# A change to a kernel

A Trainium2 kernel in raw Bass. Each change is traced through the code before it is run; then its result is given, and at the end why.

## The inputs

From the reference program:

~~~python
kernel_name = 'mk_adaln_ffn_d2_seqx_r4_e2e80c'
~~~

The reference program's inputs, by name, type and shape:

~~~text
x: float32 [32, 64, 1024]
cond_512: float32 [32, 128]
L0_cond_weights: float32 [4, 64, 64, 3]
L0_cond_biases: float32 [4, 64]
L0_cond_mod_w: float32 [4, 64, 128]
L0_cond_mod_b: float32 [4, 64]
L0_ffn_A: float32 [64, 16, 1024]
L0_ffn_B: float32 [64, 1024, 16]
L0_ffn_Wr: float32 [64, 1024]
L1_cond_weights: float32 [4, 64, 64, 3]
L1_cond_biases: float32 [4, 64]
L1_cond_mod_w: float32 [4, 64, 128]
L1_cond_mod_b: float32 [4, 64]
L1_ffn_qweight: int32 [128, 1024]
L1_ffn_scales: float32 [1024, 1]
L1_ffn_zeros: float32 [1024, 1]
L1_ffn_bias: float32 [1024]
~~~

## The kernel

This version passes the check below. Parts that the changes do not touch are left out, as marked.

~~~python
from contextlib import ExitStack
import numpy as np
import concourse.bass as bass
import concourse.mybir as mybir
F32 = mybir.dt.float32
F32R = mybir.dt.float32r
I32 = mybir.dt.int32
ALU = mybir.AluOpType
ACT = mybir.ActivationFunctionType
AX = mybir.AxisListType
class Buffers:
    pass
B, C, D = 32, 64, 1024
# ... lines 14 to 16 left out
H = D // 2
DOWN_PAIRS, R_PAIRS, E_PAIRS = 3, 4, 4
NE, RANK = 64, 16
KR = NE * RANK
GROUPS = ((0, 384), (384, 768), (768, NE + KR))
ONES, QCOLS = 2, 342
KT = D // P
# ... lines 24 to 32 left out
def program(nc, t):
    with ExitStack() as outer:
        def sem(name):
            return outer.enter_context(nc.semaphore(name))
        def tensor(stack, name, shape, dt):
            return stack.enter_context(nc.sbuf_tensor(name, shape, dt))
        conv_ps = [outer.enter_context(nc.psum_tensor(f"conv_ps{i}", [P, 512], F32)) for i in range(2)]
        fold_ps = [outer.enter_context(nc.psum_tensor(f"fold_ps{i}", [P, 512], F32)) for i in range(2)]
        prod_ps = [outer.enter_context(nc.psum_tensor(f"prod_ps{i}", [P, 512], F32)) for i in range(2)]
# ... lines 42 to 54 left out
        S = Buffers()
        S.link = sem("link")
        S.edges_clear = sem("edges_clear")
        S.edges_loaded = sem("edges_loaded")
        S.edges_copied = sem("edges_copied")
        S.ident_ready = sem("ident_ready")
        S.eps_ready = sem("eps_ready")
        S.pool_link = sem("pool_link")
        S.style_loaded, S.taps_loaded, S.cols_loaded = sem("style_loaded"), sem("taps_loaded"), sem("cols_loaded")
        S.w1_loaded, S.f3_loaded, S.w2_loaded = sem("w1_loaded"), sem("f3_loaded"), sem("w2_loaded")
        S.down_loaded, S.up_loaded, S.turn_loaded = sem("down_loaded"), sem("up_loaded"), sem("turn_loaded")
        S.down_blurred, S.up_blurred, S.turn_blurred = sem("down_blurred"), sem("up_blurred"), sem("turn_blurred")
        S.hi = {g: sem(f"hi_{g}") for g in ("w1", "f3", "f2", "turn", "w2", "down")}
        S.lo = {g: sem(f"lo_{g}") for g in ("w1", "f3", "f2", "turn", "w2", "down")}
        S.down_ready = sem("down_ready")
        S.scale3_ready = sem("scale3_ready")
        S.a_hi_ready, S.a_lo_ready = sem("a_hi_ready"), sem("a_lo_ready")
        S.style_done = sem("style_done")
        S.style_sq_ready = sem("style_sq_ready")
        S.style_tab_ready = sem("style_tab_ready")
        S.pads_ready = sem("pads_ready")
        S.squares_done = sem("squares_done")
        S.tables_ready = sem("tables_ready")
        S.inner_done = sem("inner_done")
        S.inner_ready = sem("inner_ready")
        S.root_ready = sem("root_ready")
        S.bias4_ready = sem("bias4_ready")
        S.edge_ready = sem("edge_ready")
        S.edge_done = sem("edge_done")
        S.edges_done = sem("edges_done")
        S.fold3_done = sem("fold3_done")
        S.fold_in_hi = sem("fold_in_hi")
        S.fold_in_ready = sem("fold_in_ready")
        S.fold3_ready = sem("fold3_ready")
        S.fold2_done = sem("fold2_done")
        S.fold3_hi = sem("fold3_hi")
        S.fold2_ready = sem("fold2_ready")
        S.fold2_lo = sem("fold2_lo")
        S.cond_done = sem("cond_done")
        S.cond_out = sem("cond_out")
        S.fold2_hi = sem("fold2_hi")
        S.xin_loaded0 = sem("xin_loaded0")
        S.xin_loaded1 = sem("xin_loaded1")
        S.layer1_done = sem("layer1_done")
        S.xin_hi = sem("xin_hi")
        S.xin_split = sem("xin_split")
        S.cond_ready = sem("cond_ready")
        S.layer1_scaled = sem("layer1_scaled")
        S.layer1_hi = sem("layer1_hi")
        S.layer1_ready = sem("layer1_ready")
        S.turned = sem("turned")
        S.xt_hi = sem("xt_hi")
        S.xt_ready = sem("xt_ready")
        S.x1_ready = sem("x1_ready")
        S.hidden_done = sem("hidden_done")
        S.gated = sem("gated")
        S.gated_turned = sem("gated_turned")
        S.hgt_ready = sem("hgt_ready")
        S.out_done = sem("out_done")
        S.top_max = sem("top_max")
        S.exp_ready = sem("exp_ready")
        S.hgt_hi = sem("hgt_hi")
        S.tail = sem("tail")
        S.res_loaded = sem("res_loaded")
        S.slot_loaded = [sem(f"slot_loaded{k}") for k in range(SLOTS)]
        S.rowsum_read = sem("rowsum_read")
        S.zeros_added = sem("zeros_added")
        S.biased = sem("biased")
        S.y_ready = sem("y_ready")
        S.x1_stored = sem("x1_stored")
        S.quant_loaded = sem("quant_loaded")
        S.consts_loaded = sem("consts_loaded")
        S.ident_clear = sem("ident_clear")
        S.ones_ready = sem("ones_ready")
        S.y_stored = sem("y_stored")
        S.last_stored = sem("last_stored")
        S.quant_ready = sem("quant_ready")
        S.nibble_ready = sem("nibble_ready")
        S.b_hi_ready = sem("b_hi_ready")
        S.b_lo_ready = sem("b_lo_ready")
        S.a_loaded = [sem(f"a_loaded{k}") for k in range(KT)]
        S.b_loaded = [sem(f"b_loaded{k}") for k in range(KT)]
# ... lines 137 to 155 left out
        def setup_inputs(stack, L, s):
            T = lambda n, s: tensor(stack, f"L{L}_{n}", s, F32)
# ... lines 158 to 163 left out
        def setup_kept(stack, L, s):
            T = lambda n, s: tensor(stack, f"L{L}_{n}", s, F32)
            s.cols = T("cols", [P, 2 * LAYERS])
# ... lines 167 to 169 left out
        def setup_down(stack, L, s):
            T = lambda n, s: tensor(stack, f"L{L}_{n}", s, F32)
            s.down_three = T("down_three", [P, 4, C])
            s.down_raw, s.down_sum = T("down_raw", [P, 4, C]), T("down_sum", [P, 2, C])
        def setup_up(stack, L, s):
            T = lambda n, s: tensor(stack, f"L{L}_{n}", s, F32)
# ... lines 176 to 178 left out
        def setup_turn(stack, L, s):
            T = lambda n, s: tensor(stack, f"L{L}_{n}", s, F32)
            s.turn_raw, s.turn_out, s.turn_in = T("turn_raw", [P, 11, C]), T("turn_out", [P, 8, C]), T("turn_in", [P, 8, C])
        def setup_edges(stack, L, s):
            T = lambda n, s, d=F32: tensor(stack, f"L{L}_{n}", s, d)
# ... lines 184 to 194 left out
        mod_b = lambda s, l: s.cols[:, l:l + 1]
        bias_of = lambda s, l: s.cols[:, LAYERS + l:LAYERS + l + 1]
# ... lines 197 to 215 left out
        def edge_copies(v, s, bufs):
            v.wait_ge(S.x1_ready, 2 * NPAIR + 1)
# ... lines 218 to 302 left out
        def blur_turn(pool, L, s):
# ... lines 304 to 310 left out
            for tile, (first, second) in enumerate(TURN_TILES):
                two = slice(first, second + 1, second - first) if second > first else slice(first, second - 1 if second else None, second - first)
# ... lines 313 to 363 left out
        def edge_tensor(pe, L, s, layer):
# ... lines 365 to 369 left out
            if layer == 0:
                last = products(sides(prod_ps[0], 3), (0, 1), tiles(w1_hi), tiles(w1_lo), part(s.edge_hi, 0, 3), part(s.edge_lo, 0, 3))
            elif layer == 1:
                for m in range(2):
                    last = products(sides(prod_ps[m], 2), (2 * m, 2 * m + 1), tiles(s.turn_hi), tiles(s.turn_lo), part(s.edge_hi, 1, 2), part(s.edge_lo, 1, 2))
            elif layer == 2:
                last = products(sides(prod_ps[0], 3), (0, 1), tiles(s.w2_hi), tiles(s.w2_lo), part(s.edge_hi, 2, 3), part(s.edge_lo, 2, 3))
            else:
                for side in range(2):
                    one = lambda w: (lambda i: w[3][:, side, i, :])
                    last = products(prod_ps[1][:, side * B:(side + 1) * B], (2 + side, 1 + side, side), windows(s.down_hi), windows(s.down_lo), one(s.edge_hi), one(s.edge_lo))
            last.then_inc(S.edge_done, 1)
        def edge_vector(v, L, s, step):
            V = nc.vector
            lo_half, hi_half = slice(0, C), slice(C, P)
            def wide(tab, like, rows=slice(0, P)):
# ... lines 386 to 401 left out
            if step == 1:
                v.wait_ge(S.edge_done, 4 * L + 1)
                link(v, V.tensor_tensor(s.scaled[:, :, :, :].rearrange("p s j b -> p (s j) b"), prod_ps[0][:, 0:6 * B].rearrange("p (j b) -> p j b", b=B),
                                        wide(scale1, 6), ALU.mult))
                for side, rows, src, dst in ((0, lo_half, slice(0, 3), slice(0, 3)), (0, hi_half, slice(0, 2), slice(1, 3)),
                                             (1, lo_half, slice(1, 3), slice(0, 2)), (1, hi_half, slice(0, 3), slice(0, 3))):
# ... lines 408 to 410 left out
            if step == 2:
                v.wait_ge(S.edge_done, 4 * L + 2)
                link(v, V.memset(s.edge[2][:, :, :, :], 0.0))
                for m in range(2):
                    four = s.scaled[:, :, 0:2, :]
                    for side in range(2):
                        last = V.tensor_tensor(four[:, side, :, :], prod_ps[m][:, side * 2 * B:(side + 1) * 2 * B].rearrange("p (j b) -> p j b", b=B), wide(scale2, 2), ALU.mult)
                    link(v, last)
                    moves = [((0, lo_half, slice(0, 2), slice(0, 3, 2)), (0, hi_half, slice(0, 1), slice(2, 3)),
                              (1, lo_half, slice(1, 2), slice(1, 2)), (1, hi_half, slice(0, 2), slice(1, 4, 2))),
                             ((0, slice(0, P), slice(0, 2), slice(1, 4, 2)), (1, slice(0, P), slice(0, 2), slice(0, 3, 2)))][m]
# ... lines 422 to 427 left out
            if step == 3:
                v.wait_ge(S.edge_done, 4 * L + 3)
                six = lambda ap: ap[:, :, :, :].rearrange("p s j b -> p (s j) b")
                link(v, V.tensor_tensor(six(s.scaled), prod_ps[0][:, 0:6 * B].rearrange("p (j b) -> p j b", b=B), wide(scale3, 6), ALU.mult))
                link(v, V.tensor_tensor(six(s.edge[3]), six(s.scaled), wide(s.bias3, 6), ALU.add))
                parts(3)
            if step == 4:
                v.wait_ge(S.edge_done, 4 * L + 4)
                link(v, V.tensor_tensor(cond_edge[:, :, :], prod_ps[1][:, 0:2 * B].rearrange("p (s b) -> p s b", s=2), wide(demod_tab[:, 3, :], 2), ALU.mult))
# ... lines 437 to 440 left out
        def conv_buffers(b):
            T = lambda n, s, d=F32R: tensor(outer, n, s, d)
# ... lines 443 to 451 left out
        def level_buffers(conv, L):
            b = Buffers()
            b.first_sample = B * L
            b.x_hi, b.x_lo, b.h_hi, b.h_lo = conv.x_hi, conv.x_lo, conv.h_hi, conv.h_lo
            b.v_hi, b.v_lo, b.r_hi, b.r_lo, b.e_hi, b.e_lo = conv.v_hi, conv.v_lo, conv.r_hi, conv.r_lo, conv.e_hi, conv.e_lo
            return b
        def act_fold_start(act, c, bufs, first=False):
# ... lines 459 to 471 left out
        def pe_fold3(pe, c, bufs, first=False):
# ... lines 473 to 486 left out
        def act_fold3(act, c, bufs, first=False):
# ... lines 488 to 501 left out
        def pe_fold2(pe, c, bufs, first=False):
            pe.wait_ge(S.fold3_ready, 2 * c + 2)
            if first:
                pe.wait_ge(S.lo["f2"], bufs.first_sample // B + 1)
            if not first or bufs.first_sample:
                pe.wait_ge(S.fold2_hi, 2 * c)
                pe.wait_ge(S.fold2_ready, c)
            for n, (tile, m, block) in enumerate(FOLD2):
                out = fold_ps[1][:, block * P:(block + 2) * P]
                for i, (w, r) in enumerate(((fold2_hi, bufs.r_hi), (fold2_hi, bufs.r_lo), (fold2_lo, bufs.r_hi))):
                    last = nc.tensor.matmul(out, windows(w)(tile), r[:, m:R_PAIRS:2, :, :], start=(n == 0 and i == 0),
                                            stop=(n == len(FOLD2) - 1 and i == 2), skip_group_check=True)
            last.then_inc(S.fold2_done, 1)
        def act_fold2(act, c, bufs, first=False):
            act.wait_ge(S.fold2_done, c + 1)
            if not first or bufs.first_sample:
                act.wait_ge(S.cond_done, 2 * c)
            flat = lambda ap: ap.rearrange("p q a m -> p (q a) m")
            blocks = fold_ps[1][:, :].rearrange("p (q o) -> p q o", o=C)
            hi = bufs.e_hi
            nc.scalar.activation(flat(hi[:, :, :, 0:C]), blocks, ACT.Identity).then_inc(S.fold2_hi, 1)
            act.wait_ge(S.fold2_hi, 2 * c + 1)
            nc.scalar.activation(flat(hi[0:C, :, :, C:P]), flat(hi[C:P, :, :, 0:C]).bitcast(F32), ACT.Identity)
            nc.scalar.activation(flat(hi[C:P, 0:E_PAIRS - 1, :, C:P]), flat(hi[0:C, 1:E_PAIRS, :, 0:C]).bitcast(F32), ACT.Identity).then_inc(S.fold2_hi, 1)
        def dve_fold2(v, c, bufs):
            flat = lambda ap: ap.rearrange("p q a m -> p (q a) m")
            blocks = fold_ps[1][:, :].rearrange("p (q o) -> p q o", o=C)
            v.wait_ge(S.fold2_hi, 2 * c + 1)
            lo = bufs.e_lo
            low(flat(lo[:, :, :, 0:C]), blocks, flat(bufs.e_hi[:, :, :, 0:C])).then_inc(S.fold2_lo, 1)
            v.wait_ge(S.fold2_lo, c + 1)
            nc.vector.tensor_copy(flat(lo[0:C, :, :, C:P]), flat(lo[C:P, :, :, 0:C]).bitcast(F32))
            nc.vector.tensor_copy(flat(lo[C:P, 0:E_PAIRS - 1, :, C:P]), flat(lo[0:C, 1:E_PAIRS, :, 0:C]).bitcast(F32)).then_inc(S.fold2_ready, 1)
        def act_split(act, c, a, bufs, first=False):
# ... lines 536 to 542 left out
        def dve_split(v, c, a, bufs, first=False):
# ... lines 544 to 551 left out
        def pe_layer1(pe, c, a, bufs, first=False):
# ... lines 553 to 556 left out
                pe.wait_ge(S.cond_out, 2 * c + a - 1)
            cut = lambda w: (lambda i: w[a][:, i:i + H])
            products(conv_ps[a][:, :], (0, 1), tiles(w1_hi), tiles(w1_lo), cut(bufs.x_hi), cut(bufs.x_lo)).then_inc(S.layer1_done, 1)
        def act_layer1(act, c, a, bufs):
            act.wait_ge(S.layer1_done, 2 * c + a + 1)
            act.nop(nofuse=True)
            ps, hi = conv_ps[a], bufs.h_hi[a]
            nc.scalar.activation(ps[:, :], ps[:, :], ACT.Identity, bias=at(bias1, c, a, bufs), scale=at(scale1, c, a, bufs)).then_inc(S.layer1_scaled, 1)
            act.wait_ge(S.layer1_scaled, 2 * c + a + 1)
            nc.scalar.activation(hi[0:C, 1:H + 1], ps[0:C, :], ACT.Identity)
            nc.scalar.activation(hi[C:P, 2:H + 2], ps[C:P, :], ACT.Identity).then_inc(S.layer1_hi, 1)
        def dve_layer1(v, c, a, bufs):
            v.wait_ge(S.layer1_hi, 2 * c + a + 1)
            low(bufs.h_lo[a][0:C, 1:H + 1], conv_ps[a][0:C, :], bufs.h_hi[a][0:C, 1:H + 1])
            low(bufs.h_lo[a][C:P, 2:H + 2], conv_ps[a][C:P, :], bufs.h_hi[a][C:P, 2:H + 2]).then_inc(S.layer1_ready, 1)
        def pe_cond(pe, c, a, bufs):
            if a == 0:
                pe.wait_ge(S.fold2_hi, 2 * c + 2)
                pe.wait_ge(S.fold2_ready, c + 1)
            pe.wait_ge(S.layer1_ready, 2 * c + a + 1)
            cut = lambda w: (lambda q: w[a][:, q:q + H])
            products(conv_ps[a][:, :], (3, 2, 1, 0), tiles(bufs.e_hi[:, :, a, :]), tiles(bufs.e_lo[:, :, a, :]), cut(bufs.h_hi), cut(bufs.h_lo)).then_inc(S.cond_done, 1)
        def act_cond(act, c, a, bufs):
            act.wait_ge(S.cond_done, 2 * c + a + 1)
            act.nop(nofuse=True)
            nc.scalar.activation(bufs.cond[:, a, 1:H - 1], conv_ps[a][:, 1:H - 1], ACT.Identity, bias=at(bias4, c, a, bufs),
                                 scale=at(demod_tab[:, LAYERS - 1, :], c, a, bufs)).then_inc(S.cond_out, 1)
        def act_ends(act, c, a, bufs):
            n = 2 * c + a - bufs.first_sample
            ends = cond_edge[:, :, n:n + 1] if isinstance(n, int) else cond_edge[:, :, bass.ds(n, 1)]
            nc.scalar.activation(bufs.cond[:, a, 0:H:H - 1], ends.rearrange("p s u -> p (s u)"), ACT.Identity).then_inc(S.cond_ready, 1)
        def dve_pads(v, bufs):
            for a in range(2):
                for w in (bufs.h_hi[a], bufs.h_lo[a]):
                    nc.vector.memset(w[0:C, 0:1].bitcast(F32), 0.0)
                    nc.vector.memset(w[0:C, H + 1:H + 3].bitcast(F32), 0.0)
                    nc.vector.memset(w[C:P, 0:2].bitcast(F32), 0.0)
                    nc.vector.memset(w[C:P, H + 2:H + 3].bitcast(F32), 0.0)
            for w in (bufs.e_hi, bufs.e_lo):
                nc.vector.memset(w[C:P, E_PAIRS - 1, :, C:P].bitcast(F32), 0.0)
        def pe_turn(pe, f, bufs, packed):
            for a in range(2):
                pe.wait_ge(S.cond_ready, 2 * f + a + 1)
                for j in range(4):
                    cols = slice(j, H, 4) if packed else slice(j * P, (j + 1) * P)
                    last = nc.tensor.transpose(turn_ps[a][:, j * P:(j + 1) * P], bufs.cond[:, a, cols], ident[:, :])
                last.then_inc(S.turned, 1)
        def act_turn(act, f, bufs):
            for a in range(2):
                act.wait_ge(S.turned, 2 * f + a + 1)
                nc.scalar.activation(bufs.xt_hi[:, :, a * C:(a + 1) * C], turn_ps[a][:, :].rearrange("p (k o) -> p k o", k=KT),
                                     ACT.Identity).then_inc(S.xt_hi, 1)
        def dve_turn(v, f, bufs):
            for a in range(2):
                v.wait_ge(S.xt_hi, 2 * f + a + 1)
# ... lines 612 to 626 stand in the diff
            last.then_inc(S.hidden_done, 1)
        def pe_gated_turn(pe, f, bufs):
            for n in range(2):
                pe.wait_ge(S.gated, 3 * f + n + 2)
# ... lines 631 to 642 stand in the diff
            last.then_inc(S.out_done, 1)
        def act_exp(act, f, bufs):
            act.wait_ge(S.top_max, f + 1)
            nc.scalar.activation(bufs.gate_exp[:, :], bufs.scores[:, :], ACT.Exp, bias=bufs.neg_max[:, 0:1]).then_inc(S.exp_ready, 1)
        def act_gated_turn(act, f, bufs):
            for n in range(2):
                act.wait_ge(S.gated_turned, 2 * f + n + 1)
                nc.scalar.activation(bufs.xt_hi[:, 4 * n:4 * n + 4, :], turn_ps[n][:, :].rearrange("p (k o) -> p k o", k=4),
                                     ACT.Identity).then_inc(S.hgt_hi, 1)
        TOP_STEPS = 9
        def dve_route(v, f, bufs):
            V = nc.vector
            n = [0]
            def step(ins):
                n[0] += 1
                ins.then_inc(S.tail, 1)
                v.wait_ge(S.tail, TOP_STEPS * f + n[0])
                v.nop(nofuse=True)
            v.wait_ge(S.hidden_done, 3 * f + 1)
            step(V.tensor_copy(bufs.scores[:, :], hidden_ps[0][:, 0:NE]))
            step(V.max(bufs.top[:, 0:8], bufs.scores[:, :]))
            V.tensor_scalar(bufs.neg_max[:, :], bufs.top[:, 0:1], -1.0, None, ALU.mult).then_inc(S.top_max, 1)
            step(V.match_replace(bufs.rest[:, :], bufs.top[:, 0:8], bufs.scores[:, :], LOWEST))
            step(V.max(bufs.top[:, 8:16], bufs.rest[:, :]))
            step(V.match_replace(bufs.rest2[:, :], bufs.top[:, 8:16], bufs.rest[:, :], LOWEST))
            step(V.tensor_tensor(bufs.chosen[:, :], bufs.rest2[:, :], bufs.scores[:, :], ALU.is_lt))
            v.wait_ge(S.exp_ready, f + 1)
            step(V.tensor_tensor(bufs.gate[:, :], bufs.gate_exp[:, :], bufs.chosen[:, :], ALU.mult))
            step(V.tensor_reduce(bufs.norm[:, 0:1], bufs.gate[:, :], AX.X, ALU.add))
            step(V.reciprocal(bufs.norm[:, 1:2], bufs.norm[:, 0:1]))
            V.tensor_scalar(bufs.norm[:, 2:3], bufs.norm[:, 1:2], LORA_SCALE, None, ALU.mult)
        def dve_gate(v, f, n, bufs):
            v.wait_ge(S.hidden_done, 3 * f + n + 1)
            by_rank = lambda ap: ap.rearrange("p (r k) -> p r k", k=NE)
            first, end = max(GROUPS[n][0], NE), GROUPS[n][1]
            shift = GROUPS[n][0]
            nc.vector.tensor_tensor(by_rank(bufs.gated[:, first - NE:end - NE]), by_rank(hidden_ps[n][:, first - shift:end - shift]),
                                    bufs.gate[:, :].unsqueeze(1).broadcast_to([P, (end - first) // NE, NE]), ALU.mult).then_inc(S.gated, 1)
        def dve_gated_turn(v, f, bufs):
            for n in range(2):
                v.wait_ge(S.hgt_hi, 2 * f + n + 1)
                low(bufs.xt_lo[:, 4 * n:4 * n + 4, :], turn_ps[n][:, :].rearrange("p (k o) -> p k o", k=4),
                    bufs.xt_hi[:, 4 * n:4 * n + 4, :]).then_inc(S.hgt_ready, 1)
        def dve_first_residual(v, f, bufs):
            v.wait_ge(S.res_loaded, 16 * (f + 1))
            for n in range(2):
                cols = slice(n * 512, (n + 1) * 512)
                v.wait_ge(S.out_done, 2 * f + n + 1)
                nc.vector.scalar_tensor_tensor(out=bufs.res[:, cols], in0=prod_ps[n][:, :], scalar=bufs.norm[:, 2:3], in1=bufs.res[:, cols],
                                               op0=ALU.mult, op1=ALU.add).then_inc(S.x1_ready, 1)
        def evicted(f, n=0):
            return 2 * NPAIR + 3 * (f - NPAIR) + n + 1
        def pe_quant(pe, f, n, bufs, apart=False):
            if n == 0:
                pe.wait_ge(S.xt_ready, 2 * f + 2)
            if n == 0 or apart:
                pe.wait_ge(S.x1_ready, evicted(f - 1, n + 1) if apart else evicted(f))
            cols = slice(n * QCOLS, (n + 1) * QCOLS)
            out = (conv_ps[0] if apart and n == 2 else hidden_ps[n])[:, 0:QCOLS]
            for k in range(KT):
                nc.tensor.matmul(out, bufs.xt_hi[:, k, :], bufs.quant[:, k, cols], start=(k == 0), stop=False)
                last = nc.tensor.matmul(out, bufs.xt_lo[:, k, :], bufs.quant[:, k, cols], start=False, stop=(k == KT - 1))
            last.then_inc(S.out_done, 1)
        def dve_second_residual(v, f, bufs, apart=False, last=False):
            g = f - NPAIR
            thirds = [slice(max(n * QCOLS, ONES) - ONES, (n + 1) * QCOLS - ONES) for n in range(3)]
            v.wait_ge(S.biased, g + 1)
            v.wait_ge(S.out_done, evicted(f))
            nc.vector.tensor_scalar(bufs.neg_sum[:, :], hidden_ps[0][:, 0:1], -1.0, None, ALU.mult).then_inc(S.rowsum_read, 1)
            for n, cols in enumerate(thirds):
                ps = conv_ps[0] if apart and n == 2 else hidden_ps[n]
                if n:
                    v.wait_ge(S.out_done, evicted(f, n))
                nc.vector.tensor_tensor(bufs.scaled[:, cols], ps[:, QCOLS - (cols.stop - cols.start):QCOLS], bufs.scales[:, cols], ALU.mult).then_inc(S.x1_ready, 1)
# ... lines 717 to 722 left out
                if last:
                    v.wait_ge(S.x1_ready, evicted(f, n + 1))
                    nc.vector.tensor_tensor(bufs.res[:, cols], bufs.res[:, cols], bufs.scaled[:, cols], ALU.add).then_inc(S.y_ready, 1)
            if not last:
                v.wait_ge(S.zeros_added, g + 1)
                v.wait_ge(S.x1_ready, evicted(f, 3))
                nc.vector.tensor_tensor(bufs.res[:, :], bufs.res[:, :], bufs.scaled[:, :], ALU.add).then_inc(S.y_ready, 1)
        set0, set1 = Buffers(), Buffers()
        conv = Buffers()
        conv_buffers(conv)
        level0 = ExitStack()
        buf0 = level_buffers(conv, 0)
        T0 = lambda n, s, d=F32: tensor(level0, n, s, d)
        buf0.a_hi = T0("a_hi", [P, KT, NE + KR], F32R)
        with ExitStack() as stage:
            a_raw = tensor(stage, "a_raw", [P, KT, NE + KR], F32)
        buf0.a_lo = T0("a_lo", [P, KT, NE + KR], F32R)
        buf0.scores, buf0.rest, buf0.rest2 = T0("scores", [P, NE]), T0("rest", [P, NE]), T0("rest2", [P, NE])
        buf0.chosen = buf0.rest
        buf0.gate_exp, buf0.gate, buf0.top = T0("gate_exp", [P, NE]), T0("gate", [P, NE]), T0("top", [P, 2 * 8])
        buf0.neg_max, buf0.norm = T0("neg_max", [P, 1]), T0("norm", [P, 3])
        buf0.cond = T0("cond0", [P, 2, H])
# ... lines 745 to 748 left out
        buf0.b_hi = T0("b_hi", [P, KT, D], F32R)
# ... lines 750 to 754 left out
        with ExitStack() as stage:
            b_raw = tensor(stage, "b_raw", [P, KT, D], F32)
        buf0.b_lo = T0("b_lo", [P, KT, D], F32R)
        buf0.xt, buf0.res = T0("xt0", [P, KT, 2, P], F32R), T0("res0", [P, D])
        buf0.xt_hi, buf0.xt_lo = buf0.xt[:, :, 0, :], buf0.xt[:, :, 1, :]
        setup_inputs(level0, 1, set1)
        setup_kept(level0, 1, set1)
        buf0.gated = buf0.cond[:, :, :].rearrange("p a h -> p (a h)")
# ... lines 763 to 765 left out
        buf1 = [level_buffers(conv, 1) for _ in range(SLOTS)]
# ... lines 767 to 773 left out
        quant = T1("quant", [P, KT, ONES + D], F32R)
        buf1[0].cond = T1("cond10", [P, 2, H])
        scales, zeros, bias = T1("scales", [P, D]), T1("zeros", [P, D]), T1("bias", [P, D])
        for n, b in enumerate(buf1):
# ... lines 778 to 781 left out
            b.xt_hi, b.xt_lo = T1(f"xt_hi1{n}", [P, KT, P], F32R), T1(f"xt_lo1{n}", [P, KT, P], F32R)
# ... lines 783 to 787 left out
        def act_a(act, first, end):
            act_chunks(act, first, end, S.a_loaded, a_raw, buf0.a_hi, S.a_hi_ready)
        def act_b(act, first, end):
            act_chunks(act, first, end, S.b_loaded, b_raw, buf0.b_hi, S.b_hi_ready)
        def dve_a(v, first, end):
            for k in range(first, end):
                v.wait_ge(S.a_hi_ready, k + 1)
                low(buf0.a_lo[:, k, :], a_raw[:, k, :], buf0.a_hi[:, k, :]).then_inc(S.a_lo_ready, 1)
        def dve_b(v, first, end):
            for k in range(first, end):
                v.wait_ge(S.b_hi_ready, k + 1)
                low(buf0.b_lo[:, k, :], b_raw[:, k, :], buf0.b_hi[:, k, :]).then_inc(S.b_lo_ready, 1)
# ... lines 800 to 817 left out
        def _(sp):
            first_loads(sp, 0, set0)
            sp.dma_start(set0.cols[:, :], t["L0_cols"]).then_inc(S.cols_loaded, 16)
# ... lines 821 to 824 left out
            for k in range(KT):
# ... lines 826 to 833 left out
            for k in range(KT):
# ... lines 835 to 837 left out
            sp.dma_start(set1.cols[:, :], t["L1_cols"]).then_inc(S.cols_loaded, 16)
# ... lines 839 to 849 left out
            sp.wait_ge(S.hidden_done, 3 * NPAIR)
# ... lines 851 to 855 left out
            edge_loads(sp, set1, slice(0, B - 2))
# ... lines 857 to 865 left out
            for n in range(3):
                cols = slice(max(n * QCOLS, ONES) - ONES, (n + 1) * QCOLS - ONES)
                sp.wait_ge(S.y_ready, NPAIR + n)
                sp.dma_start(out_pairs[NPAIR - 1][:, cols], buf1[(END - 1) % SLOTS].res[:, cols]).then_inc(S.last_stored, 16)
            sp.wait_ge(S.last_stored, 48)
        @block.gpsimd
        def _(pool):
# ... lines 873 to 885 left out
            def next_residual(i):
                pool.wait_ge(S.x1_ready, 2 * i + 3)
# ... lines 888 to 898 left out
            pool.wait_ge(S.hidden_done, 3 * NPAIR)
# ... lines 900 to 903 left out
                blurred_lo(pool, 1, set1, group)
            pool.wait_ge(S.x1_ready, 2 * NPAIR + 1)
            pool.dma_start(x_scratch[NPAIR - 1], buf0.res[:, :]).then_inc(S.x1_stored, 16)
            pool.wait_ge(S.x1_stored, 16 * NPAIR)
            pool.wait_ge(S.edges_copied, 1)
            def load_residual(f, slot):
                pool.dma_start(buf1[slot].res[:, :], x_scratch[f - NPAIR]).then_inc(S.slot_loaded[slot], 16)
            def add_bias(slot, loads):
                b = buf1[slot]
                pool.wait_ge(S.slot_loaded[slot], 16 * loads)
                nc.gpsimd.tensor_tensor(b.res[:, :], b.res[:, :], b.bias[:, :], ALU.add).then_inc(S.biased, 1)
            def store_output(f, slot):
                pool.wait_ge(S.y_ready, f - NPAIR + 1)
                pool.dma_start(out_pairs[f - NPAIR], buf1[slot].res[:, :]).then_inc(S.y_stored, 16)
            for f in range(FIRST, FIRST + SLOTS):
                load_residual(f, f % SLOTS)
            pool.wait_ge(S.consts_loaded, 16 * 3)
            pool.wait_ge(S.edges_done, 2)
            add_bias(FIRST % SLOTS, 1)
            with pool.Fori(0, (END - FIRST - 1 - AHEAD) // SLOTS) as n:
                for j in range(SLOTS):
                    f = SLOTS * n + (FIRST + j)
                    slot = (FIRST + j) % SLOTS
                    add_bias((slot + 1) % SLOTS, n + (1 if j + 1 < SLOTS else 2))
                    store_output(f, slot)
                    pool.wait_ge(S.y_stored, 16 * (f - NPAIR) + 16)
                    load_residual(f + SLOTS, slot)
            for f in range(END - 1 - AHEAD, END - 1):
                add_bias((f + 1) % SLOTS, (f + 1 - FIRST) // SLOTS + 1)
                store_output(f, f % SLOTS)
                if f + SLOTS < END:
                    pool.wait_ge(S.y_stored, 16 * (f - NPAIR) + 16)
                    load_residual(f + SLOTS, f % SLOTS)
            pool.wait_ge(S.y_stored, 16 * (NPAIR - 1))
        @block.tensor
        def _(pe):
            style_tensor(pe, 0, set0)
            squares_tensor(pe, 0, set0)
            for a in range(2):
                pe_layer1(pe, 0, a, buf0, True)
            edge_tensor(pe, 0, set0, 0)
            pe_fold3(pe, 0, buf0, True)
            inner_tensor(pe, 0, set0, 0)
            edge_tensor(pe, 0, set0, 1)
            pe_fold2(pe, 0, buf0, True)
            inner_tensor(pe, 0, set0, 1)
            edge_tensor(pe, 0, set0, 2)
            pe_cond(pe, 0, 0, buf0)
            edge_tensor(pe, 0, set0, 3)
            pe_cond(pe, 0, 1, buf0)
            pe.wait_ge(S.ident_ready, 1)
            def first_step(i, first, conv=buf0):
                c = i + 1
                second = conv is not buf0
                pe_layer1(pe, c, 0, conv, second)
# ... lines 959 to 966 stand in the diff
                pe_gated_turn(pe, i, buf0)
# ... lines 968 to 978 stand in the diff
            f = NPAIR - 2
            first_step(f, False)
            style_tensor(pe, 1, set1)
            for n in (1, 2):
                pe_hidden(pe, f, n, buf0)
            first_products(f)
            squares_tensor(pe, 1, set1)
            for n in range(2):
                pe_adapter_out(pe, f, buf0, n)
            slot = lambda f: buf1[f % SLOTS]
            f, c = NPAIR - 1, NPAIR
            first_step(f, False, slot(c))
            inner_tensor(pe, 1, set1, 0)
            for n in (1, 2):
                pe_hidden(pe, f, n, buf0)
            inner_tensor(pe, 1, set1, 1)
            first_products(f, conv=slot(c))
            pe.wait_ge(S.bias4_ready, 2)
            pe_fold3(pe, c + 1, slot(c + 1))
            pe_adapter_out(pe, f, buf0, 0)
            pe_fold2(pe, c + 1, slot(c + 1))
            pe_layer1(pe, c + 1, 0, slot(c + 1))
            pe_adapter_out(pe, f, buf0, 1)
            c = NPAIR + 1
            pe_layer1(pe, c, 1, slot(c))
            pe_fold3(pe, c + 1, slot(c + 1))
            pe_cond(pe, c, 0, slot(c))
            pe_cond(pe, c, 1, slot(c))
            pe.wait_ge(S.x1_ready, 2 * NPAIR + 1)
            edge_tensor(pe, 1, set1, 0)
            c = NPAIR + 2
            pe_fold2(pe, c, slot(c))
            pe_layer1(pe, c, 0, slot(c))
            edge_tensor(pe, 1, set1, 1)
            pe_layer1(pe, c, 1, slot(c))
            pe_fold3(pe, c + 1, slot(c + 1))
            for a in range(2):
                pe_cond(pe, c, a, slot(c))
            i, c = NPAIR, NPAIR + AHEAD
            pe_fold2(pe, c, slot(c))
            pe_layer1(pe, c, 0, slot(c))
            edge_tensor(pe, 1, set1, 2)
            pe_layer1(pe, c, 1, slot(c))
            edge_tensor(pe, 1, set1, 3)
            pe_cond(pe, c, 0, slot(c))
            pe_turn(pe, i, slot(i), True)
            pe_cond(pe, c, 1, slot(c))
            pe.wait_ge(S.quant_ready, KT)
            pe.wait_ge(S.ones_ready, 1)
            for n in range(3):
                pe_quant(pe, i, n, slot(i))
            def second_step(i, bufs, after=None):
                c = i + AHEAD
                pe_layer1(pe, c, 0, bufs)
                pe.wait_ge(S.x1_ready, evicted(i))
# ... lines 1034 to 1037 left out
                pe_fold2(pe, c, bufs)
# ... lines 1039 to 1041 left out
                if after:
                    pe.wait_ge(S.x1_ready, evicted(i, 3))
# ... lines 1044 to 1059 left out
            pe_turn(pe, f + 2, slot(f + 2), True)
            pe_quant(pe, f + 1, 1, slot(f + 1), True)
            pe_quant(pe, f + 1, 2, slot(f + 1), True)
            for n in range(3):
                pe_quant(pe, f + 2, n, slot(f + 2), True)
        @block.scalar
        def _(act):
            def edge_tiles(L, s):
                act.wait_ge(S.turn_blurred, L + 1)
                tile_hi(L, s, "turn")
                act.wait_ge(S.w2_loaded, 16 * (L + 1))
                tile_hi(L, s, "w2")
                tile_hi(L, s, "down")
            def ready(L):
                act.wait_ge(S.bias4_ready, L + 1)
                act.wait_ge(S.edges_done, L + 1)
            def split(c, bufs, first=False):
                for a in range(2):
                    act_split(act, c, a, bufs, first)
            nc.scalar.preload_act_table(ACT.Sqrt)
            act.wait_ge(S.w1_loaded, 16)
            tile_hi(0, set0, "w1")
            act.wait_ge(S.pads_ready, 1)
            split(0, buf0, True)
            act.wait_ge(S.f3_loaded, 16)
            tile_hi(0, set0, "f3")
            act_root(act, 0, set0)
            act_down(act, 0, set0)
            act.wait_ge(S.up_blurred, 1)
            tile_hi(0, set0, "f2")
            act_fold_start(act, 0, buf0, True)
            edge_tiles(0, set0)
            act.wait_ge(S.tables_ready, 1)
            act_layer1(act, 0, 0, buf0)
            act_fold3(act, 0, buf0, True)
            act_layer1(act, 0, 1, buf0)
            act_a(act, 0, 1)
            act_fold2(act, 0, buf0, True)
            split(1, buf0)
            act_a(act, 1, 5)
            ready(0)
            act_cond(act, 0, 0, buf0)
            act_ends(act, 0, 0, buf0)
            act_a(act, 5, 7)
            act_cond(act, 0, 1, buf0)
            act_ends(act, 0, 1, buf0)
            nc.scalar.preload_act_table(ACT.Exp)
            def first_step(i, first, conv=buf0):
                c = i + 1
                second = conv is not buf0
                act_turn(act, i, buf0)
                if first:
                    act_a(act, 7, KT)
                act_layer1(act, c, 0, conv)
                act_fold3(act, c, conv, second)
# ... lines 1115 to 1124 stand in the diff
                first_step(i, first)
                act_gated_turn(act, i, buf0)
                for a in range(2):
                    act_cond(act, c, a, buf0)
                    act_ends(act, c, a, buf0)
                split(c + 1, buf0)
            first_pair(0, True)
            with act.Fori(1, NPAIR - 2) as i:
                first_pair(i)
            f, c = NPAIR - 2, NPAIR - 1
            act_fold_start(act, c, buf0)
            first_step(f, False)
            act.wait_ge(S.w1_loaded, 32)
            tile_hi(1, set1, "w1")
            act.wait_ge(S.f3_loaded, 32)
            tile_hi(1, set1, "f3")
            act_gated_turn(act, f, buf0)
            for a in range(2):
                act_cond(act, c, a, buf0)
                act_ends(act, c, a, buf0)
            split(NPAIR, buf1[NPAIR % SLOTS], True)
            act_root(act, 1, set1)
            act_down(act, 1, set1)
            act.wait_ge(S.up_blurred, 2)
            tile_hi(1, set1, "f2")
            nc.scalar.preload_act_table(ACT.Exp)
            slot = lambda f: buf1[f % SLOTS]
            f, c = NPAIR - 1, NPAIR
            act_fold_start(act, c, slot(c), True)
            act.wait_ge(S.tables_ready, 2)
            first_step(f, False, slot(c))
            act_fold_start(act, c + 1, slot(c + 1))
            act_gated_turn(act, f, buf0)
            act.wait_ge(S.bias4_ready, 2)
            for a in range(2):
                act_cond(act, c, a, slot(c))
            c = NPAIR + 1
            split(c, slot(c))
            act_fold3(act, c, slot(c))
            edge_tiles(1, set1)
            act_nibbles(act, 0, 4)
            act_fold2(act, c, slot(c))
            act_fold_start(act, c + 1, slot(c + 1))
            act_layer1(act, c, 0, slot(c))
            act_nibbles(act, 4, 6)
            act_layer1(act, c, 1, slot(c))
            act_fold3(act, c + 1, slot(c + 1))
            split(c + 1, slot(c + 1))
            act_cond(act, c, 0, slot(c))
            act.wait_ge(S.edges_copied, 1)
            act_nibbles(act, 6, KT)
            act_cond(act, c, 1, slot(c))
            c = NPAIR + 2
            act_fold_start(act, c + 1, slot(c + 1))
            act_fold2(act, c, slot(c))
# ... lines 1180 to 1186 left out
            act_fold2(act, c, slot(c))
# ... lines 1188 to 1200 left out
            def second_step(i, bufs, last=False):
                c = i + AHEAD
                act_turn(act, i, bufs)
                act_layer1(act, c, 0, bufs)
                act_fold3(act, c, bufs)
                act_layer1(act, c, 1, bufs)
                act_fold2(act, c, bufs)
                if not last:
                    split(c + 1, bufs)
                    act_fold_start(act, c + 1, bufs)
                for a in range(2):
                    act_cond(act, c, a, bufs)
                    act_ends(act, c, a, bufs)
                    if last and a == 0:
                        act_turn(act, i + 1, slot(i + 1))
            loops = (END - FIRST - 1 - AHEAD) // SLOTS
            with act.Fori(0, loops - 1) as n:
                for j in range(SLOTS):
                    second_step(SLOTS * n + (FIRST + 1 + j), buf1[(FIRST + 1 + j) % SLOTS])
            for j in range(SLOTS):
                f = FIRST + 1 + SLOTS * (loops - 1) + j
                second_step(f, slot(f), last=(j == SLOTS - 1))
            for f in range(END - AHEAD + 1, END):
                act_turn(act, f, slot(f))
        @block.vector
        def _(v):
            v.sem_inc(S.x1_ready, 1)
            v.sem_inc(S.rowsum_read, 1)
            for a in range(2):
                nc.vector.memset(x_in[a][0:C, H:H + 1], 0.0)
                pads = nc.vector.memset(x_in[a][C:P, 0:1], 0.0)
            pads.then_inc(S.pads_ready, 1)
            def split(c, bufs, first=False):
                for a in range(2):
                    dve_split(v, c, a, bufs, first)
            dve_pads(v, conv)
            sums_vector(v, 0, set0)
            style_vector(v, 0, set0)
            raw_lo(v, 0, set0, "w1")
            split(0, buf0, True)
            raw_lo(v, 0, set0, "f3")
            edge_vector(v, 0, set0, 0)
            tables_vector(v, 0, set0)
            dve_fold_start(v, 0, buf0)
            edge_vector(v, 0, set0, 1)
            dve_fold3(v, 0, buf0)
            inner_vector(v, 0, set0, 0)
            raw_lo(v, 0, set0, "w2")
            dve_layer1(v, 0, 0, buf0)
            edge_vector(v, 0, set0, 2)
            inner_vector(v, 0, set0, 1)
            dve_layer1(v, 0, 1, buf0)
            dve_fold2(v, 0, buf0)
            edge_vector(v, 0, set0, 3)
            split(1, buf0)
            edge_vector(v, 0, set0, 4)
            dve_a(v, 0, 4)
# ... lines 1258 to 1274 stand in the diff
                first_step(i, first)
                first_gates(i, first)
# ... lines 1277 to 1284 stand in the diff
            with v.Fori(1, NPAIR - 2) as i:
                first_pair(i)
            slot = lambda f: buf1[f % SLOTS]
            f, c = NPAIR - 2, NPAIR - 1
            dve_fold_start(v, c, buf0)
            first_step(f)
            sums_vector(v, 1, set1)
            first_gates(f)
            for n in (1, 2):
                dve_gate(v, f, n, buf0)
            style_vector(v, 1, set1)
            raw_lo(v, 1, set1, "w1")
            raw_lo(v, 1, set1, "f3")
            dve_gated_turn(v, f, buf0)
            split(NPAIR, slot(NPAIR), True)
            tables_vector(v, 1, set1)
            dve_fold_start(v, NPAIR, slot(NPAIR))
            dve_first_residual(v, f, buf0)
            f, c = NPAIR - 1, NPAIR
            first_step(f, conv=slot(c))
            first_gates(f, conv=slot(c))
            inner_vector(v, 1, set1, 0)
            dve_fold_start(v, c + 1, slot(c + 1))
            for n in (1, 2):
                dve_gate(v, f, n, buf0)
            inner_vector(v, 1, set1, 1)
            dve_gated_turn(v, f, buf0)
            c = NPAIR + 1
            split(c, slot(c))
            dve_fold3(v, c, slot(c))
            v.wait_ge(S.quant_loaded, 16)
            v.wait_ge(S.turn_blurred, 2)
            nc.vector.memset(quant[:, :, 0:ONES].bitcast(F32), 1.0).then_inc(S.ones_ready, 1)
            dve_nibbles(v, 0, 4)
            v.wait_ge(S.res_loaded, 16 * NPAIR)
            dve_fold2(v, c, slot(c))
            dve_fold_start(v, c + 1, slot(c + 1))
            dve_nibbles(v, 4, 5)
            dve_layer1(v, c, 0, slot(c))
            dve_nibbles(v, 5, 6)
            dve_first_residual(v, f, buf0)
            edge_copies(v, set1, buf0)
            dve_layer1(v, c, 1, slot(c))
            edge_vector(v, 1, set1, 0)
            dve_nibbles(v, 6, KT)
            c = NPAIR + 2
            dve_fold3(v, c, slot(c))
            split(c, slot(c))
            edge_vector(v, 1, set1, 1)
            dve_fold_start(v, c + 1, slot(c + 1))
            raw_lo(v, 1, set1, "w2")
            dve_fold2(v, c, slot(c))
            for a in range(2):
                dve_layer1(v, c, a, slot(c))
            c = NPAIR + AHEAD
# ... lines 1340 to 1342 left out
            dve_fold2(v, c, slot(c))
# ... lines 1344 to 1353 left out
            def second_step(i, bufs, last=False):
# ... lines 1355 to 1359 left out
                dve_fold2(v, c, bufs)
# ... lines 1361 to 1383 left out
def level_arrays(cond, w, biases, mod_w, mod_b):
# ... lines 1385 to 1387 left out
    cols = np.concatenate([twice(mod_b).T, twice(biases).T], axis=1)
# ... lines 1389 to 1392 left out
    return {
        "head": head, "cols": cols, "taps": w.transpose(2, 0, 1, 3),
# ... lines 1395 to 1400 left out
def lay_out(inputs):
# ... lines 1402 to 1411 left out
    rows = lambda m: m.reshape(m.shape[0], KT // 2, P, 2).transpose(2, 1, 3, 0).reshape(P, KT, m.shape[0])
    out["adapter_in"] = np.concatenate([rows(a["L0_ffn_Wr"]), rows(a["L0_ffn_A"].transpose(1, 0, 2).reshape(KR, D))], axis=2)
    b = polyphase(a["L0_ffn_B"].transpose(0, 2, 1))
    out["adapter_out"] = b.reshape(NE, KT, 2, D).transpose(2, 0, 1, 3).reshape(P, KT, D)
# ... lines 1416 to 1433 left out
~~~

## The check

Each version is built for the chip and then run in the instruction-level simulator with its race detector on. The run must end, and the outputs must be finite and agree with the reference within bounds. A version can fail by a data race, a semaphore race, a deadlock, NaN or inf, wrong values, a read of memory that it has not written, or a refusal by the build. The simulator fills memory that was never written with NaN and refuses most reads of bytes that still belong to an earlier tile.

## Change 1, to the kernel above

~~~diff
--- before.py
+++ after.py
@@ -612,15 +612,32 @@
                 low(bufs.xt_lo[:, :, a * C:(a + 1) * C], turn_ps[a][:, :].rearrange("p (k o) -> p k o", k=KT),
                     bufs.xt_hi[:, :, a * C:(a + 1) * C]).then_inc(S.xt_ready, 1)
         hidden_ps = (prod_ps[0], prod_ps[1], turn_ps[1])
-        def pe_hidden(pe, f, n, bufs, first=False):
+        def pe_hidden_hi(pe, f, n, bufs):
             if n == 0:
                 pe.wait_ge(S.xt_ready, 2 * f + 2)
                 pe.wait_ge(S.x1_ready, 2 * f + 1)
             cols = slice(*GROUPS[n])
             out = hidden_ps[n][:, 0:cols.stop - cols.start]
             for k in range(KT):
-                if first and n == 0:
+                if n == 0:
+                    pe.wait_ge(S.a_hi_ready, k + 1)
+                for w in (bufs.xt_hi, bufs.xt_lo):
+                    nc.tensor.matmul(out, w[:, k, :], bufs.a_hi[:, k, cols], start=(k == 0 and w is bufs.xt_hi), stop=False)
+        def pe_hidden_lo(pe, f, n, bufs):
+            cols = slice(*GROUPS[n])
+            out = hidden_ps[n][:, 0:cols.stop - cols.start]
+            for k in range(KT):
+                if n == 0:
                     pe.wait_ge(S.a_lo_ready, k + 1)
+                last = nc.tensor.matmul(out, bufs.xt_hi[:, k, :], bufs.a_lo[:, k, cols], start=False, stop=(k == KT - 1))
+            last.then_inc(S.hidden_done, 1)
+        def pe_hidden(pe, f, n, bufs):
+            if n == 0:
+                pe.wait_ge(S.xt_ready, 2 * f + 2)
+                pe.wait_ge(S.x1_ready, 2 * f + 1)
+            cols = slice(*GROUPS[n])
+            out = hidden_ps[n][:, 0:cols.stop - cols.start]
+            for k in range(KT):
                 nc.tensor.matmul(out, bufs.xt_hi[:, k, :], bufs.a_hi[:, k, cols], start=(k == 0), stop=False)
                 nc.tensor.matmul(out, bufs.xt_hi[:, k, :], bufs.a_lo[:, k, cols], start=False, stop=False)
                 last = nc.tensor.matmul(out, bufs.xt_lo[:, k, :], bufs.a_hi[:, k, cols], start=False, stop=(k == KT - 1))
@@ -631,12 +648,25 @@
                 for j in range(4):
                     last = nc.tensor.transpose(turn_ps[n][:, j * P:(j + 1) * P], bufs.gated[:, n * 512 + j * P:n * 512 + (j + 1) * P], ident[:, :])
                 last.then_inc(S.gated_turned, 1)
-        def pe_adapter_out(pe, f, bufs, n, first=False):
+        def pe_adapter_out_hi(pe, f, bufs, n):
             pe.wait_ge(S.hgt_ready, 2 * f + 2)
             cols = slice(n * 512, (n + 1) * 512)
             for k in range(KT):
-                if first and n == 0:
+                if n == 0:
+                    pe.wait_ge(S.b_hi_ready, k + 1)
+                for w in (bufs.xt_hi, bufs.xt_lo):
+                    nc.tensor.matmul(prod_ps[n][:, :], w[:, k, :], bufs.b_hi[:, k, cols], start=(k == 0 and w is bufs.xt_hi), stop=False)
+        def pe_adapter_out_lo(pe, f, bufs, n):
+            cols = slice(n * 512, (n + 1) * 512)
+            for k in range(KT):
+                if n == 0:
                     pe.wait_ge(S.b_lo_ready, k + 1)
+                last = nc.tensor.matmul(prod_ps[n][:, :], bufs.xt_hi[:, k, :], bufs.b_lo[:, k, cols], start=False, stop=(k == KT - 1))
+            last.then_inc(S.out_done, 1)
+        def pe_adapter_out(pe, f, bufs, n):
+            pe.wait_ge(S.hgt_ready, 2 * f + 2)
+            cols = slice(n * 512, (n + 1) * 512)
+            for k in range(KT):
                 nc.tensor.matmul(prod_ps[n][:, :], bufs.xt_hi[:, k, :], bufs.b_hi[:, k, cols], start=(k == 0), stop=False)
                 nc.tensor.matmul(prod_ps[n][:, :], bufs.xt_hi[:, k, :], bufs.b_lo[:, k, cols], start=False, stop=False)
                 last = nc.tensor.matmul(prod_ps[n][:, :], bufs.xt_lo[:, k, :], bufs.b_hi[:, k, cols], start=False, stop=(k == KT - 1))
@@ -959,8 +989,16 @@
                 pe_turn(pe, i, buf0, False)
                 pe_layer1(pe, c, 1, conv)
                 pe_fold3(pe, c, conv, second)
-                pe_hidden(pe, i, 0, buf0, first)
-                pe_fold2(pe, c, conv, second)
+                if first:
+                    for n in range(3):
+                        pe_hidden_hi(pe, i, n, buf0)
+                        if n == 1:
+                            pe_fold2(pe, c, conv)
+                    for n in range(3):
+                        pe_hidden_lo(pe, i, n, buf0)
+                else:
+                    pe_hidden(pe, i, 0, buf0)
+                    pe_fold2(pe, c, conv, second)
             def first_products(i, first=False, conv=buf0):
                 c = i + 1
                 pe_cond(pe, c, 0, conv)
@@ -968,11 +1006,18 @@
                 pe_cond(pe, c, 1, conv)
             def first_pair(i, first):
                 first_step(i, first)
-                for n in (1, 2):
-                    pe_hidden(pe, i, n, buf0)
+                if not first:
+                    for n in (1, 2):
+                        pe_hidden(pe, i, n, buf0)
                 first_products(i)
-                for n in range(2):
-                    pe_adapter_out(pe, i, buf0, n, first)
+                if first:
+                    for n in range(2):
+                        pe_adapter_out_hi(pe, i, buf0, n)
+                    for n in range(2):
+                        pe_adapter_out_lo(pe, i, buf0, n)
+                else:
+                    for n in range(2):
+                        pe_adapter_out(pe, i, buf0, n)
             first_pair(0, True)
             with pe.Fori(1, NPAIR - 2) as i:
                 first_pair(i, False)
@@ -1115,10 +1160,12 @@
                 act_layer1(act, c, 1, conv)
                 if first:
                     act_b(act, 0, 3)
-                act_exp(act, i, buf0)
-                act_fold2(act, c, conv)
-                if first:
+                    act_fold2(act, c, conv)
+                    act_exp(act, i, buf0)
                     act_b(act, 3, KT)
+                else:
+                    act_exp(act, i, buf0)
+                    act_fold2(act, c, conv)
             def first_pair(i, first=False):
                 c = i + 1
                 act_fold_start(act, c, buf0)
@@ -1258,17 +1305,18 @@
             def first_step(i, first=False, conv=buf0):
                 c = i + 1
                 dve_turn(v, i, buf0)
-                if first:
-                    dve_a(v, 4, KT)
                 dve_layer1(v, c, 0, conv)
                 dve_fold3(v, c, conv)
                 dve_layer1(v, c, 1, conv)
+                if first:
+                    dve_a(v, 4, KT)
             def first_gates(i, first=False, conv=buf0):
+                if first:
+                    dve_fold2(v, i + 1, conv)
                 dve_route(v, i, buf0)
                 dve_gate(v, i, 0, buf0)
-                dve_fold2(v, i + 1, conv)
-                if first:
-                    dve_b(v, 0, 4)
+                if not first:
+                    dve_fold2(v, i + 1, conv)
             def first_pair(i, first=False):
                 c = i + 1
                 dve_fold_start(v, c, buf0)
@@ -1277,8 +1325,10 @@
                 for n in (1, 2):
                     dve_gate(v, i, n, buf0)
                 if first:
-                    dve_b(v, 4, KT)
+                    dve_b(v, 0, 1)
                 dve_gated_turn(v, i, buf0)
+                if first:
+                    dve_b(v, 1, KT)
                 split(c + 1, buf0)
                 dve_first_residual(v, i, buf0)
             first_pair(0, True)
~~~

### Trace

1. The hunks, in the diff's order.
 - `pe_hidden_hi`/`pe_hidden_lo` are new and `pe_hidden` loses `first`. They touch `hidden_ps` = `prod_ps[0]`, `prod_ps[1]`, `turn_ps[1]`, and `a_hi_ready`, `a_lo_ready`, `hidden_done`.
 - `pe_adapter_out_hi`/`_lo` are new and `pe_adapter_out` loses `first`. They touch `prod_ps[n]`, and `b_hi_ready`, `b_lo_ready`, `out_done`.
 - PE `first_step`: trip 0 runs hi 0, hi 1, fold2, hi 2, lo 0, lo 1, lo 2.
 - PE `first_pair`: trip 0 skips hidden 1 and 2 here, and runs adapter hi 0, 1, lo 0, 1.
 - ACT `first_step`: on the first trip `act_fold2` comes before `act_exp`, then `act_b(3, KT)`.
 - DVE `first_step`: `dve_a(4, KT)` moves behind `dve_layer1(c, 1)`.
 - DVE `first_gates`: on the first trip `dve_fold2` comes before the route, and `dve_b(0, 4)` leaves.
 - DVE `first_pair`: `dve_b(0, 1)` before and `dve_b(1, KT)` after `dve_gated_turn`.

2. Callers and arguments. Remaining calls are `pe_hidden(pe, f, n, buf0)` and `pe_adapter_out(pe, f, buf0, n)`; none passes `first`. `pe_fold2(pe, c, conv)` on trip 0 has `conv` = buf0, so `second` was False; the default matches. `w is bufs.xt_hi` compares stored attributes, set once by `buf0.xt_hi, buf0.xt_lo = ...`, so it is true exactly for the first of the pair. Names resolve.

3. Accumulation groups. Each hi phase starts at k=0 with `xt_hi` and ends with `stop=False`; lo adds with `start=False` and stops at k=7. Does another start in the same bank clear the bits between? Between hi 0 and lo 0 the PE writes `prod_ps[1]`, `fold_ps[1]` (fold2) and `turn_ps[1]`. These are separately allocated tensors; `fold_ps[1]` takes a full 512 fp32, one bank. The Trainium skill (PSUM) states that `first_mm` clears only the bank of its output, so three open groups in three banks do not disturb each other. The declaration of `turn_ps` is left out, but the old code already kept `hidden_ps[2]` and the rest live together. For the adapter, `prod_ps[0]` and `prod_ps[1]` are two banks. The sum is hi·hi + lo·hi + hi·lo, the same three products. Closed.

4. Do DVE or ACT touch an open bank? Hi 0 waits `xt_ready` >= 2 (f=0), so both `dve_turn` reads of `turn_ps[0]` and `turn_ps[1]` are finished before hi 2 writes `turn_ps[1]`; ACT's reads precede them through `xt_hi`. `prod_ps[0]` and `prod_ps[1]` were last read by edge work. `edge_vector` step 4 reads `prod_ps[1]`, and `pe_turn` waits `cond_ready`, which comes from `act_ends` after `ready(0)` waits `edges_done`. While the groups are open, DVE runs layer1, fold3, `dve_a` and fold2 (`conv_ps`, `fold_ps`, SBUF). ACT runs layer1, fold3, `act_b`, fold2, also elsewhere. The route reads `prod_ps[0]` only after `hidden_done` 1, from lo 0, the last write there. Gate 1 waits 2, gate 2 waits 3. No overlap.

5. Removed waits. Old `a_lo_ready` k+1 also implied `a_hi`. Now hi 0 waits `a_hi_ready` 1..8 and lo 0 waits `a_lo_ready` 1..8 on the same PE queue, so n=1 and n=2 and later trips follow. Both semaphores rise from one engine in order. `dve_a` writes `a_lo` over `a_raw` in place, chunk by chunk, after `a_hi_ready` k+1, hence after ACT's read. The same holds for `b_hi_ready` 1..8 and `b_lo_ready` 1..8 in the adapter.

6. Deadlock, trip 0, c=1. ACT: fold start, `act_turn`, `act_a(7, 8)`, layer1 0, fold3, layer1 1, `act_b(0, 3)`, fold2, exp, `act_b(3, 8)`, gated turn, conds, split. DVE: `dve_turn`, layer1 0, fold3, layer1 1, `dve_a(4, 8)`, fold2, route, gates 0..2, `dve_b(0, 1)`, gated turn, `dve_b(1, 8)`, split, residual.
 - PE hi 0 needs `a_hi_ready` 8: ACT gives it ahead of layer1. PE layer1 1 and fold3 are ahead of hi 0, so ACT's layer1 is served.
 - PE fold2 needs `fold3_ready` 4, `fold2_hi` 2, `fold2_ready` 1: the fold3 pieces of c=1 and the results of c=0. None depends on `a_lo`.
 - ACT fold2 needs `fold2_done` 2, given after hi 0 and hi 1, which want no DVE work beyond `dve_turn`. It also needs `cond_done` 2, long past.
 - DVE fold2 needs `fold2_hi` 3, from ACT fold2 before `act_exp`. Had `act_exp` stayed first, it would have waited for `top_max` from a route behind DVE fold2; the ACT order changes with it, so no cycle.
 - PE lo 0 needs `a_lo_ready` 8: `dve_a` stands before DVE fold2.
 - `act_exp` needs `top_max` 1: route after `hidden_done` 1. Route needs `exp_ready` 1. Both advance.

7. The second half of trip 0. `pe_cond(1, 0)` needs `fold2_hi` 4, `fold2_ready` 2, `layer1_ready` 3: all issued before the gates. `pe_gated_turn` needs `gated` 2 and 3; gate 2 has then read `turn_ps[1]`, so the transposes may write it. `act_gated_turn` follows `act_b(3, 8)`, which on the printed lines needs loaded chunks; `act_chunks` and the SP lines are left out. `dve_b(0, 1)` needs `b_hi_ready` 1, already given. `dve_gated_turn` gives `hgt_ready` 2; adapter hi needs this and `b_hi_ready` 8. `dve_b(1, 8)` then feeds lo. DVE split(2) needs ACT split after `cond_done` 4; `pe_cond(1, 1)` precedes the adapter on the PE. The residual waits `out_done` 1 and 2, each incremented once by lo. If the b loads wait on `a_lo_ready`, `dve_a` precedes anything needing `act_b`, so that path also moves.

8. Reuse hazards. Could `xt_hi` be overwritten before the lo pass reads it? `act_gated_turn` waits `gated_turned`, behind lo 2 on the PE; the next `act_turn` waits `turned`, behind adapter lo. The skill states that matmuls complete in program order, so these increments cover the reads. `e_lo` is rewritten in DVE fold2 after `fold2_hi` 3, which followed `cond_done` 2, so the old reads are done. `gated` aliases `cond`, and its writers still stand behind `hidden_done` and `gated_turned`.

9. Middle and last trips. In Fori i=1..NPAIR-3 the else branches give the old order on all three engines; counts per trip are 3 `hidden_done`, 2 `out_done`, 9 `tail` steps. Trip 0 leaves 3, 2 and 9 as before, so `3 * f + 1` and `2 * f + n + 1` still meet.

10. Forecast. The riskiest new access is hi 2 into `turn_ps[1]`, opened early and kept open across the lo passes; `pe.wait_ge(S.xt_ready, 2 * f + 2)` and the `gated` waits close it. The riskiest ordering, fold2 against exp, moves together on ACT and DVE. No fault follows from the printed lines; a pass is expected.

Verdict before the run: it passes the check (chance of passing: 90 in 100).

### Result

The version passed the check. It also gave the right result on a Trainium2 chip.

## Why change 1 passed

A near version deadlocked:

~~~text
DeadlockException: Deadlock detected!
simulate(): machine quiescent with 10 timeline(s) still parked — deadlock:
  Core 0: DVE waits for ACT, ACT waits for DVE.
  The program has branches, so an instruction said to be still to come may never run.
  Core 0: DVE is stuck at I-4182 (TensorTensor, kernel.py:139): fold2_hi (Sem158) is 2 and must be >= 3. ACT I-3023 (Activation, kernel.py:522) would add 1, but comes 2 instructions after I-3020, where ACT is stuck; 25 more instructions would add to it.
[cut]
~~~

From that version to this one:

~~~diff
--- before.py
+++ after.py
@@ -1161,8 +1161,10 @@
                 if first:
                     act_b(act, 0, 3)
-                act_exp(act, i, buf0)
-                act_fold2(act, c, conv)
-                if first:
+                    act_fold2(act, c, conv)
+                    act_exp(act, i, buf0)
                     act_b(act, 3, KT)
+                else:
+                    act_exp(act, i, buf0)
+                    act_fold2(act, c, conv)
             def first_pair(i, first=False):
                 c = i + 1
~~~

The easiest place to break was the first trip, where DVE now runs `dve_fold2(v, i + 1, conv)` before `dve_route(v, i, buf0)`. With c=1 this fold2 waits for `fold2_hi` 3 (`v.wait_ge(S.fold2_hi, 2 * c + 1)`), which only the first activation of ACT's `act_fold2` adds. `act_exp` waits for `top_max` 1, which `dve_route` adds. So on ACT, fold2 must come before exp, and this version writes `act_fold2(act, c, conv)` above `act_exp(act, i, buf0)` under `if first:`.

The near version kept exp first. Its message fits: DVE I-4182 is stuck with `fold2_hi` 2 where 3 is needed, and ACT I-3023, which would add 1, comes 2 instructions after I-3020, where ACT is stuck. The message as printed, which is cut, does not name what I-3020 awaits, but it says that ACT waits for DVE. In the code `act_fold2` awaits only increments from PE before its first activation, and the step just before it, `act_exp`, awaits `top_max` from DVE. The rule comes from the code: each queue issues in order, and two queues cannot each wait for an increment that stands later in the other.

With the ACT order changed, `act_fold2` needs `fold2_done` 2 from PE, which comes after `pe_hidden_hi` 0 and 1 and depends on neither the route nor exp. Later trips keep exp first on ACT and the route first on DVE.

The trace in hindsight. Step 6 decided it: it stated that with `act_exp` first ACT would wait on "a route behind DVE fold2", exactly the near version's order. One phrase there is too wide: hi 0 and hi 1 "want no DVE work beyond `dve_turn`". Hi 0 also waits `x1_ready` 1, which DVE's opening `v.sem_inc(S.x1_ready, 1)` supplies, so the conclusion stands. Its DVE list also leaves out the `dve_fold_start(v, c, buf0)` that opens the trip; that stands before everything listed and is not moved, so nothing changes. The recounted values hold: `fold3_ready` 4, `cond_done` 2, `gated` 2 and 3, 9 tail steps. Steps 3, 4, 5 and 7 leaned on left-out lines: the `turn_ps` declaration, where `edges_done` rises, `act_chunks` and the SP loads. The run settles for this version that these neither deadlocked nor raced in the simulator; the chip gave the right result.

To carry over. When a change reorders two waiting steps on one engine's queue, list for each the increment it awaits and check that the engine giving it issues the matching steps in a compatible order, on the first trip separately from the loop.
